# A change to a kernel

A Trainium2 kernel in Tile for eight cores. Each change is traced through the code before it is run; then its result is given, and at the end why.

## The reference

~~~python
import numpy as np
import jax
import jax.numpy as jnp
def _softmax(x, axis=-1):
    return jax.nn.softmax(x, axis=axis)
def _gelu(x):
    return jax.nn.gelu(x, approximate=True)
def _silu(x):
    return jax.nn.silu(x)
def _sigmoid(x):
    return jax.nn.sigmoid(x)
def _layernorm(x, axis=-1, eps=1e-5):
    m = jnp.mean(x, axis=axis, keepdims=True)
    v = jnp.var(x, axis=axis, keepdims=True)
    return (x - m) / jnp.sqrt(v + eps)
def _scatter_add(tgt, idx, src, axis=0):
    return tgt.at[idx].add(src)
def _segment_sum(src, seg, n):
    return jax.ops.segment_sum(src, seg, n)
kernel_name = 'mk_adj_preln_d2_adj_128_77babb'
def setup_float32(seed: int = 0):
    np.random.seed(seed)
    _w = jnp.asarray
    def _rec_inputs():
        import jax
        import jax.numpy as jnp
        _gk = jax.random.key(0)
        x = 7.22e-05 + 1 * jax.random.normal(jax.random.fold_in(_gk, 1), (8, 2048, 128), jnp.float32)
        _a = jax.random.bernoulli(jax.random.fold_in(_gk, 2), 0.0078125, (2048, 2048))
        _a = jnp.logical_or(_a, jnp.swapaxes(_a, -1, -2))
        _a = jnp.logical_or(_a, jnp.eye(2048, dtype=bool))
        _af = _a.astype(jnp.float32)
        _af = _af * jax.random.uniform(jax.random.fold_in(_gk, 3), (2048, 2048), jnp.float32, 0.05, 0.000976562)
        adj = _af
        return x, adj
    x, adj = _rec_inputs()
    def _L0_gnn_setup():
        import jax, jax.numpy as jnp
        import numpy as np
        B, N, F_IN, F_OUT, ORDERS = (32, 2048, 128, 128, 2)
        NUM_MATRICES = 2 * ORDERS + 1
        def _cheb_hops(x0, A, orders):
            hops = []
            x1 = jnp.einsum('bnf,nw->bwf', x0, A)
            hops.append(x1)
            xk_1, xk_2 = (x1, x0)
            for _ in range(2, orders + 1):
                x2 = 2.0 * jnp.einsum('bnf,nw->bwf', xk_1, A) - xk_2
                hops.append(x2)
                xk_1, xk_2 = (x2, xk_1)
            return hops
        key = jax.random.key(0)
        k1, k2, k3, k4, k5 = jax.random.split(key, 5)
        X = jax.random.normal(k1, (B, N, F_IN), dtype=jnp.float32)
        A1 = jax.random.uniform(k2, (N, N), dtype=jnp.float32) * (2.0 / N)
        A2 = jax.random.uniform(k3, (N, N), dtype=jnp.float32) * (2.0 / N)
        stdv = 1.0 / np.sqrt(F_OUT)
        Theta1 = jax.random.uniform(k4, (F_IN * NUM_MATRICES, F_OUT), dtype=jnp.float32, minval=-stdv, maxval=stdv)
        bias = jax.random.uniform(k5, (F_OUT,), dtype=jnp.float32, minval=-stdv, maxval=stdv)
        return {'X': X, 'A1': A1, 'A2': A2, 'Theta1': Theta1, 'bias': bias}
    _L0_gnn_all = _L0_gnn_setup()
    _L0_gnn_in = {k: v for k, v in _L0_gnn_all.items() if k in ('Theta1', 'bias', )}
    del _L0_gnn_all
    def _L1_gnn_setup():
        import jax, jax.numpy as jnp
        import numpy as np
        B, N, F_IN, F_OUT = (4, 4096, 128, 128)
        NEG_SLOPE = 0.2
        EDGE_PROB = 0.05
        key = jax.random.key(0)
        kx, ka, kw, ks, kd = jax.random.split(key, 5)
        x = jax.random.normal(kx, (B, N, F_IN), dtype=jnp.float32)
        a = (jax.random.uniform(ka, (N, N)) < EDGE_PROB).astype(jnp.float32)
        a = a.at[jnp.arange(N), jnp.arange(N)].set(1.0)
        bw = float(np.sqrt(6.0 / (F_IN + F_OUT)))
        w = jax.random.uniform(kw, (F_IN, F_OUT), minval=-bw, maxval=bw, dtype=jnp.float32)
        ba = float(np.sqrt(6.0 / (1 + F_OUT)))
        a_src = jax.random.uniform(ks, (F_OUT,), minval=-ba, maxval=ba, dtype=jnp.float32)
        a_dst = jax.random.uniform(kd, (F_OUT,), minval=-ba, maxval=ba, dtype=jnp.float32)
        return {'x': x, 'a': a, 'w': w, 'a_src': a_src, 'a_dst': a_dst}
    _L1_gnn_all = _L1_gnn_setup()
    _L1_gnn_in = {k: v for k, v in _L1_gnn_all.items() if k in ('w', 'a_src', 'a_dst', )}
    del _L1_gnn_all
    return {
        "x": x,
        "adj": adj,
        "L0_gnn_Theta1": _L0_gnn_in["Theta1"],
        "L0_gnn_bias": _L0_gnn_in["bias"],
        "L1_gnn_w": _L1_gnn_in["w"],
        "L1_gnn_a_src": _L1_gnn_in["a_src"],
        "L1_gnn_a_dst": _L1_gnn_in["a_dst"],
    }
def reference_float32(x, adj, L0_gnn_Theta1, L0_gnn_bias, L1_gnn_w, L1_gnn_a_src, L1_gnn_a_dst):
    import jax
    import jax.numpy as jnp
    def _L0_gnn_ref(X, A1, A2, Theta1, bias):
        import jax, jax.numpy as jnp
        import numpy as np
        B, N, F_IN, F_OUT, ORDERS = (32, 2048, 128, 128, 2)
        NUM_MATRICES = 2 * ORDERS + 1
        def _cheb_hops(x0, A, orders):
            hops = []
            x1 = jnp.einsum('bnf,nw->bwf', x0, A)
            hops.append(x1)
            xk_1, xk_2 = (x1, x0)
            for _ in range(2, orders + 1):
                x2 = 2.0 * jnp.einsum('bnf,nw->bwf', xk_1, A) - xk_2
                hops.append(x2)
                xk_1, xk_2 = (x2, xk_1)
            return hops
        xs = [X] + _cheb_hops(X, A1, ORDERS) + _cheb_hops(X, A2, ORDERS)
        x = jnp.stack(xs, axis=2)
        b, n = (X.shape[0], X.shape[1])
        x = x.reshape(b, n, -1)
        out = jax.nn.relu(x @ Theta1 + bias)
        return out
    def _L1_gnn_ref(x, a, w, a_src, a_dst):
        import jax, jax.numpy as jnp
        import numpy as np
        B, N, F_IN, F_OUT = (4, 4096, 128, 128)
        NEG_SLOPE = 0.2
        EDGE_PROB = 0.05
        h = jnp.einsum('bnf,fo->bno', x, w)
        e_src = jnp.einsum('bno,o->bn', h, a_src)
        e_dst = jnp.einsum('bno,o->bn', h, a_dst)
        e = jax.nn.leaky_relu(e_src[:, :, None] + e_dst[:, None, :], negative_slope=NEG_SLOPE)
        mask = (a > 0)[None, :, :]
        e = jnp.where(mask, e, -jnp.inf)
        alpha = jax.nn.softmax(e, axis=-1)
        out = jnp.einsum('bij,bjo->bio', alpha, h)
        return out
    h = jnp.maximum(_layernorm(x, axis=-1), 0.0)
    x = x + _L0_gnn_ref(h, adj, adj, L0_gnn_Theta1, L0_gnn_bias)
    h = jnp.maximum(_layernorm(x, axis=-1), 0.0)
    x = x + _L1_gnn_ref(h, adj, L1_gnn_w, L1_gnn_a_src, L1_gnn_a_dst)
    return x
_drawn_inputs = setup_float32
def setup_float32(seed=0):
    import zlib
    import numpy as np
    out = dict(_drawn_inputs(seed))
    spreads = {}
    factors = {}
    for name, (base, spread) in spreads.items():
        noise = np.random.default_rng([zlib.crc32(name.encode()), seed]).standard_normal(out[name].shape)
        drawn = base * np.exp(spread * noise) if base else spread * noise
        out[name] = jnp.asarray(drawn.astype(out[name].dtype))
    for name, factor in factors.items():
        out[name] = (out[name] * factor).astype(out[name].dtype)
    return out
def setup_inputs():
    return {k: jnp.asarray(v).astype(jnp.bfloat16) for k, v in setup_float32(0).items()}
def reference(**inputs):
    out = reference_float32(**{k: v.astype(jnp.float32) for k, v in inputs.items()})
    return jax.tree.map(lambda v: v.astype(jnp.bfloat16), out)
~~~

## The kernel

This version passes the check below.

~~~python
from concourse import mybir, bass, libnrt
A = mybir.AluOpType
AF = mybir.ActivationFunctionType
BF = mybir.dt.bfloat16
F32 = mybir.dt.float32
E = mybir.EngineType
NB = 16
EPS = 1e-5
def input_shard_spec():
    return {"x": (("core_a", "core_b", "hbm"), None, None)}
def route(arm, dst_rank):
    lg = arm.logical - arm.logical % 8 + dst_rank
    lg %= libnrt.TRN2_NUM_CORES_PER_NODE
    pd = libnrt.logical_to_physical_core_id(lg, arm.node_id_4, trn_type="TRN2")
    ps = arm.pa.phys
    pa = libnrt.PhysicalAddress.from_phys(pd)
    assert pd // 8 == ps // 8
    return pa, libnrt.get_dma_mask_from_physical(ps, pd)
def arrivals(arm, dst_rank):
    n = 0
    base = arm.logical - arm.logical % 8
    pd = libnrt.logical_to_physical_core_id((base + dst_rank) % 128, arm.node_id_4, trn_type="TRN2")
    for r in range(8):
        ps = libnrt.logical_to_physical_core_id((base + r) % 128, arm.node_id_4, trn_type="TRN2")
        n += libnrt.get_dma_mask_from_physical(ps, pd).bit_count()
    return n
def kernel(tc, ins, outs):
    nc = tc.nc
    x, adj = ins["x"], ins["adj"]
    out = outs[0]
    pid = nc.partition_id()
    def rows(ap):
        return ap.rearrange("(c p t) f -> p c t f", c=4, t=4)
    evd = nc.dram_tensor("evd", [4, 8, 128, 512], BF)
    groups = [list(range(8))]
    with tc.sbuf_pool(name="sb", bufs=1) as sb, tc.sbuf_pool(name="wk", bufs=3) as wk, \
            tc.psum_pool(name="pp", bufs=2) as pp:
        xs = sb.tile([128, NB, 128], BF, name="xs")
        a = [sb.tile([128, 2048], BF, name=f"a{k}") for k in range(NB)]
        th = sb.tile([128, 5, 128], BF, name="th")
        wext = sb.tile([128, 129], BF, name="wext")
        bias = sb.tile([128, 128], BF, name="bias")
        nc.vector.memset(bias[:], 0.0)
        zer = sb.tile([128, 512], BF, name="zer")
        nc.vector.memset(zer[:], 0.0)
        one0 = sb.tile([128, 128], BF, name="one0")
        nc.vector.memset(one0[:], 0.0)
        nc.vector.memset(one0[0:1, :], 1.0)
        asd = sb.tile([128, 2, 128], BF, name="asd")
        for c in range(4):
            nc.sync.dma_start(out=xs[:, 4 * c:4 * c + 4, :], in_=rows(x[0])[:, c])
        av = rows(adj)
        for k in range(NB):
            nc.sync.dma_start(out=a[k][:], in_=av[:, k // 4, k % 4])
        nc.sync.dma_start(out=th[:], in_=ins["L0_gnn_Theta1"].rearrange("(m f) o -> f m o", m=5))
        nc.sync.dma_start(out=wext[:, 0:128], in_=ins["L1_gnn_w"][:, :])
        nc.sync.dma_start(out=bias[0:1, :], in_=ins["L0_gnn_bias"].rearrange("(a f) -> a f", a=1))
        nc.sync.dma_start(out=asd[:, 0, :], in_=ins["L1_gnn_a_src"].rearrange("(a f) -> a f", a=1).to_broadcast([128, 128]))
        nc.sync.dma_start(out=asd[:, 1, :], in_=ins["L1_gnn_a_dst"].rearrange("(a f) -> a f", a=1).to_broadcast([128, 128]))
        own = sb.tile([128, 2048], BF, name="own")
        nc.sync.dma_start(out=own[:], in_=adj.rearrange("(s t) w -> s t w", t=4)[bass.ds((pid // 4 + 2) * 128, 128), bass.ds(pid % 4, 1), :]
                          .rearrange("s a w -> s (a w)"))
        idn = sb.tile([128, 128], BF, name="idn")
        nc.gpsimd.memset(idn[:], 0.0)
        nc.gpsimd.affine_select(out=idn[:], in_=idn[:], pattern=[[-1, 128]], compare_op=A.not_equal,
                                fill=1.0, base=0, channel_multiplier=1)
        epst = sb.tile([128, 1], F32, name="epst")
        nc.gpsimd.memset(epst[:], EPS)
        def layernorm(src, dst, nd):
            n = src.shape[1]
            st = wk.tile([128, 4, 6], F32, name="st")
            mv = wk.tile([128, 4, 2], F32, name="mv")
            for t in range(n):
                nc.vector.bn_stats(st[:, t, :], src[:, t, :])
                nc.vector.bn_aggr(mv[:, t, :], st[:, t, :])
            rs = wk.tile([128, 4], F32, name="rs")
            nc.scalar.activation(rs[:, 0:n], mv[:, 0:n, 1], AF.Ln, bias=epst[:])
            nc.scalar.activation(rs[:, 0:n], rs[:, 0:n], AF.Exp, scale=-0.5)
            if nd < n:
                nm = wk.tile([128, 4], F32, name="nm")
                nc.vector.scalar_tensor_tensor(nm[:, nd:n], mv[:, nd:n, 0], -1.0, rs[:, nd:n], A.mult, A.mult)
            if nd:
                tmp = wk.tile([128, 4, 128], BF, name="lnt", bufs=2)
                for t in range(nd):
                    nc.vector.tensor_scalar(tmp[:, t, :], src[:, t, :], mv[:, t, 0:1], rs[:, t:t + 1], A.subtract, A.mult)
                nc.vector.tensor_scalar(dst[:, 0:nd, :], tmp[:, 0:nd, :], 0.0, None, A.max)
            for t in range(nd, n):
                nc.scalar.activation(dst[:, t, :], src[:, t, :], AF.Relu, bias=nm[:, t:t + 1], scale=rs[:, t:t + 1])
        nc.scalar.preload_act_table_set("natural_log_exp_and_others")
        h0 = [sb.tile([128, 4, 128], BF, name=f"h0_{c}") for c in range(4)]
        h0T = [sb.tile([128, 8, 128], BF, name=f"h0T_{c}") for c in range(2)]
        with tc.manual_schedule(engines={mybir.EngineType.Activation}):
            for c in range(4):
                layernorm(xs[:, 4 * c:4 * c + 4, :], h0[c][:], 4 if c == 0 else 2)
        t24 = wk.tile([128, 128], F32, name="t24", bufs=1)
        nc.vector.tensor_tensor(t24[:], th[:, 2, :], th[:, 4, :], A.add)
        thA = sb.tile([128, 128], BF, name="thA")
        nc.vector.tensor_tensor(thA[:], th[:, 0, :], t24[:], A.subtract)
        thB = sb.tile([128, 128], BF, name="thB")
        nc.vector.tensor_tensor(thB[:], th[:, 1, :], th[:, 3, :], A.add)
        thC = sb.tile([128, 128], BF, name="thC")
        nc.vector.tensor_scalar(thC[:], t24[:], 2.0, None, A.mult)
        wa = sb.tile([128, 2], F32, name="wa")
        for q in range(2):
            tmp = wk.tile([128, 128], F32, name="wtmp", bufs=1)
            nc.vector.tensor_tensor(tmp[:], wext[:, 0:128], asd[:, q, :], A.mult)
            nc.vector.reduce_sum(wa[:, q:q + 1], tmp[:], axis=mybir.AxisListType.X)
        nc.vector.tensor_copy(wext[:, 128:129], wa[:, 1:2])
        wsb = sb.tile([128, 128], BF, name="wsb")
        nc.vector.memset(wsb[:], 1.0)
        nc.vector.tensor_scalar(wsb[:], wsb[:], wa[:, 0:1], None, A.mult)
        mA = [[sb.tile([128, 4, 512], BF, name=f"mA{jc}{ic}") for ic in range(2)] for jc in range(4)]
        mB = [sb.tile([128, 8, 512], BF, name=f"mB{jc}") for jc in range(4)]
        wv = [a[k][:].rearrange("p (c q t) -> p c t q", c=4, t=4) for k in range(NB)]
        wo = own[:].rearrange("p (c q t) -> p c t q", c=4, t=4)
        p1T = [sb.tile([128, 512], BF, name=f"p1T{c}") for c in range(4)]
        p1v = [p1T[c][:].rearrange("p (q t) -> p t q", t=4) for c in range(4)]
        with tc.psum_pool(name="p1", bufs=1) as p1:
            acc = [p1.tile([128, 512], F32, name=f"acc{q}") for q in range(4)]
            for w in range(10):
                nc.tensor.matmul(acc[w % 4][:], lhsT=zer[:, 0:128], rhs=zer[:], start=True, stop=True)
            for k in range(NB):
                for q in range(4):
                    nc.tensor.matmul(acc[q][:], lhsT=h0[k // 4][:, k % 4, :], rhs=a[k][:, 512 * q:512 * q + 512],
                                     start=(k == 0), stop=(k == NB - 1))
                if k < 8 and k % 2 == 1:
                    for jc in range(4):
                        pt = pp.tile([128, 4, 256], BF, name="pt")
                        for t in range(4):
                            for kk in range(2):
                                nc.tensor.transpose(pt[:, t, 128 * kk:128 * kk + 128], wv[k - 1 + kk][:, jc, t, :], idn[:])
                        i0 = 128 * ((k - 1) % 4)
                        nc.vector.tensor_scalar(mA[jc][k // 4][:, :, i0:i0 + 256], pt[:], 0.0, None, A.is_gt)
                if k in (9, 11):
                    h = (k - 9) // 2
                    pt = pp.tile([128, 8, 128], BF, name="pt")
                    for j in range(8):
                        nc.tensor.transpose(pt[:, j, :], h0[2 * h + j // 4][:, j % 4, :], idn[:])
                    nc.scalar.copy(h0T[h][:], pt[:])
            ms = tc.manual_schedule(engines={E.PE, E.DVE, E.Activation, E.Pool})
            ms.__enter__()
            evac = [nc.vector.tensor_copy, nc.scalar.copy]
            Z = h0
            pz = [None] * 4
            def zin(c):
                pz[c] = pp.tile([128, 4, 128], F32, name="pz")
                for t in range(4):
                    nc.tensor.matmul(pz[c][:, t, :], lhsT=h0T[c // 2][:, 4 * (c % 2) + t, :], rhs=thB[:], start=True, stop=False)
                    nc.tensor.matmul(pz[c][:, t, :], lhsT=p1v[c][:, t, :], rhs=thC[:], start=False, stop=True)
            for q in range(4):
                evac[q % 2](p1T[q][:], acc[q][:])
            for c in range(4):
                zin(c)
                evac[c % 2](Z[c][:], pz[c][:])
        cc_cm = tc.collective(replica_groups=groups, shared_outs=[m[:] for m in mB] + [evd[:, :, :, :]], sems=8)
        cc = cc_cm.__enter__()
        mo = [sb.tile([128, 512], BF, name=f"mo{jc}") for jc in range(4)]
        def own_half(h):
            pt = pp.tile([128, 8, 128], BF, name="pt")
            for j in range(8):
                nc.tensor.transpose(pt[:, j, :], wo[:, 2 * h + j // 4, j % 4, :], idn[:])
            for g in range(2):
                nc.vector.tensor_scalar(mo[2 * h + g][:].rearrange("p (a b) -> p a b", a=4), pt[:, 4 * g:4 * g + 4, :], 0.0, None, A.is_gt)
                jc = 2 * h + g
                cc.remote_dma_broadcast_einops(mB[jc][:], mo[jc][:], remote_sem=cc.sems[jc], repeat="R p f -> S p R f")
        x1 = [sb.tile([128, 4, 128], F32, name=f"x1_{c}") for c in range(4)]
        hh = [sb.tile([128, 4, 129], BF, name=f"hh{c}") for c in range(4)]
        dq = [sb.tile([128, 4], F32, name=f"dq{c}") for c in range(4)]
        dv = [sb.tile([128, 4], F32, name=f"dv{c}") for c in range(4)]
        r = own[:].rearrange("p (a b) -> p a b", a=4)
        h2T = [p1T[c][:].rearrange("p (a b) -> p a b", a=4) for c in range(4)]
        pzs, lns, sd = {}, {}, {}
        def hop2(g, lo, hi):
            c, h = g // 2, g % 2
            if lo == 0:
                pzs[g] = pp.tile([128, 2, 128], F32, name="pz")
            for m in range(lo, hi):
                t, k = 2 * h + m // 18, m % 18
                o = pzs[g][:, m // 18, :]
                if k < NB:
                    nc.tensor.matmul(o, lhsT=wv[k][:, c, t, :], rhs=Z[k // 4][:, k % 4, :], start=(k == 0), stop=False)
                elif k == NB:
                    nc.tensor.matmul(o, lhsT=h0T[c // 2][:, 4 * (c % 2) + t, :], rhs=thA[:], start=False, stop=False)
                else:
                    nc.tensor.matmul(o, lhsT=one0[:], rhs=bias[:], start=False, stop=True)
        def xv(g):
            return x1[g // 2][:, 2 * (g % 2):2 * (g % 2) + 2, :]
        def post1(g):
            nc.vector.scalar_tensor_tensor(xv(g), pzs[g][:], 0.0, xs[:, 2 * g:2 * g + 2, :], A.max, A.add)
            st = wk.tile([128, 4, 6], F32, name="st")
            mv = wk.tile([128, 4, 2], F32, name="mv")
            for t in range(2):
                nc.vector.bn_stats(st[:, t, :], xv(g)[:, t, :])
            for t in range(2):
                nc.vector.bn_aggr(mv[:, t, :], st[:, t, :])
            rs = wk.tile([128, 4], F32, name="rs")
            nc.scalar.activation(rs[:, 0:2], mv[:, 0:2, 1], AF.Ln, bias=epst[:])
            nc.scalar.activation(rs[:, 0:2], rs[:, 0:2], AF.Exp, scale=-0.5)
            lns[g] = mv, rs
        def post2(g):
            mv, rs = lns[g]
            nm = wk.tile([128, 4], F32, name="nm")
            nc.vector.scalar_tensor_tensor(nm[:, 0:2], mv[:, 0:2, 0], -1.0, rs[:, 0:2], A.mult, A.mult)
            h2 = wk.tile([128, 2, 128], BF, name="h2", bufs=3)
            for t in range(2):
                nc.scalar.activation(h2[:, t, :], xv(g)[:, t, :], AF.Relu, bias=nm[:, t:t + 1], scale=rs[:, t:t + 1])
            lns[g] = h2
        def post3(g):
            c, h = g // 2, g % 2
            pt = pp.tile([128, 2, 128], BF, name="pt")
            for t in range(2):
                nc.tensor.transpose(pt[:, t, :], lns[g][:, t, :], idn[:])
            nc.scalar.copy(h2T[c][:, 2 * h:2 * h + 2, :], pt[:])
        def post4(g):
            c, h = g // 2, g % 2
            b = slice(2 * h, 2 * h + 2)
            ps = pp.tile([128, 258], F32, name="ps", tag="pt")
            for t in range(2):
                nc.tensor.matmul(ps[:, 256 + t:257 + t], lhsT=h2T[c][:, 2 * h + t, :], rhs=wext[:, 128:129], start=True, stop=True)
            nc.tensor.matmul(ps[:, 0:256], lhsT=wsb[:], rhs=h2T[c][:, b, :].rearrange("p a b -> p (a b)"), start=True, stop=True)
            ph = pp.tile([128, 2, 128], F32, name="ph", tag="pt")
            for t in range(2):
                nc.tensor.matmul(ph[:, t, :], lhsT=h2T[c][:, 2 * h + t, :], rhs=wext[:, 0:128], start=True, stop=True)
            nc.scalar.activation(dq[c][:, b], ps[:, 256:258], AF.Exp, scale=0.8)
            nc.scalar.activation(r[:, c, 256 * h:256 * h + 256], ps[:, 0:256], AF.Exp, scale=0.8)
            nc.scalar.activation(dv[c][:, b], ps[:, 256:258], AF.Exp, scale=0.2)
            sd[g] = ph
        def post5(g):
            c, h = g // 2, g % 2
            b = slice(2 * h, 2 * h + 2)
            for t in range(2):
                nc.scalar.activation(hh[c][:, 2 * h + t, 0:128], sd[g][:, t, :], AF.Copy, scale=dv[c][:, 2 * h + t:2 * h + t + 1])
            nc.scalar.copy(hh[c][:, b, 128], dv[c][:, b])
        spare = []
        def ts(jc, j0, j1, ics):
            nj, w = j1 - j0, 512 * len(ics)
            tt = spare.pop() if spare else wk.tile([128, 2048], BF, name="tt", bufs=6)[:]
            tt = tt[:, 0:nj * w].rearrange("p (j w) -> p j w", j=nj)
            rr = r[:, ics[0]:ics[-1] + 1, :].rearrange("p a b -> p (a b)")
            for t in range(nj):
                nc.vector.tensor_scalar(tt[:, t, :], rr, dq[jc][:, j0 + t:j0 + t + 1], 1.0, A.mult, A.max)
            return jc, j0, j1, ics, tt
        def tm(h, eng=None):
            jc, j0, j1, ics, tt = h
            for n, ic in enumerate(ics):
                w = tt[:, :, 512 * n:512 * n + 512]
                if ic < 2:
                    m = mA[jc][ic][:, j0:j1, :]
                else:
                    m = mB[jc][:, 4 * (ic - 2):4 * (ic - 2) + 4, 128 * j0:128 * j1].rearrange("p i (j b) -> p i j b", j=j1 - j0)
                    w = w.rearrange("p j (i b) -> p i j b", i=4)
                (eng or nc.vector).tensor_tensor(m, m, w, A.mult)
        def P(jc, jb, ic, ib):
            if ic < 2:
                return mA[jc][ic][:, jb, 128 * ib:128 * ib + 128]
            return mB[jc][:, 4 * (ic - 2) + ib, 128 * jb:128 * jb + 128]
        pg = {}
        done = {}
        def gat(ic, jcs, p2):
            if ic not in pg:
                pool, tag = [(p2, "pg0"), (p2, "pg1"), (pp, "pz"), (pp, "pt")][ic]
                pg[ic] = [pool.tile([128, 2, 129], F32, name=f"pg{ic}_{h}", tag=tag) for h in range(2)]
                done[ic] = 0
                for h in range(2):
                    nc.tensor.matmul(pg[ic][h][:].rearrange("p a b -> p (a b)"), lhsT=zer[:, 0:128], rhs=zer[:, 0:258],
                                     start=True, stop=False, skip_group_check=True)
            for jc in jcs:
                done[ic] += 1
                for jb in range(4):
                    for t in range(4):
                        nc.tensor.matmul(pg[ic][t // 2][:, t % 2, :], lhsT=P(jc, jb, ic, t), rhs=hh[jc][:, jb, :],
                                         start=False, stop=(done[ic] == 4 and jb == 3), skip_group_check=True)
        res = {}
        def fin(ic):
            res[ic] = wk.tile([128, 4, 128], BF, name="res", bufs=4)
            for h in range(2):
                rc = wk.tile([128, 2], F32, name="rc")
                nc.vector.reciprocal(rc[:], pg[ic][h][:, :, 128])
                for t in range(2):
                    nc.vector.scalar_tensor_tensor(res[ic][:, 2 * h + t, :], pg[ic][h][:, t, 0:128], rc[:, t:t + 1],
                                                   x1[ic][:, 2 * h + t, :], A.mult, A.add)
        ov = out[:, :, :].rearrange("r (c p t) f -> c r p (t f)", c=4, t=4)
        def send(ics):
            for arm in tc.SwitchCoreId([mybir.EngineType.Pool], n=256):
                pa, mask = route(arm, 0)
                for ic in ics:
                    cc.remote_dma(evd[ic, arm.logical % 8], res[ic][:].rearrange("p a b -> p (a b)"),
                                  remote_sem=cc.sems[4 + ic], pid=pa.pnc, routing_id=pa.rid, dma_engine_mask=mask)
                if arm.logical % 8 == 0:
                    for ic in ics:
                        cc.wait_inc(cc.sems[4 + ic], arrivals(arm, 0), acquire=[evd[ic]])
            for ic in ics:
                nc.sync.dma_start(out=ov[ic], in_=evd[ic], cond=pid == 0)
        with tc.psum_pool(name="p2", bufs=2) as p2:
            PL = nc.gpsimd
            hop2(0, 0, 36)
            post1(0)
            own_half(0)
            own_half(1)
            hop2(1, 0, 36)
            post2(0)
            post1(1)
            hop2(2, 0, 6)
            post3(0)
            hop2(2, 6, 18)
            post4(0)
            post2(1)
            post5(0)
            hop2(2, 18, 36)
            post1(2)
            hop2(3, 0, 6)
            post3(1)
            hop2(3, 6, 18)
            post4(1)
            post2(2)
            post5(1)
            hop2(3, 18, 36)
            tm(ts(0, 0, 4, [0]), PL)
            post1(3)
            hop2(4, 0, 6)
            post3(2)
            hop2(4, 6, 18)
            post4(2)
            post2(3)
            post5(2)
            hop2(4, 18, 36)
            tm(ts(1, 0, 2, [0]))
            post1(4)
            hop2(5, 0, 6)
            post3(3)
            hop2(5, 6, 18)
            post4(3)
            post2(4)
            post5(3)
            hop2(5, 18, 36)
            tm(ts(1, 0, 4, [1]), PL)
            post1(5)
            hop2(6, 0, 6)
            post3(4)
            hop2(6, 6, 18)
            post4(4)
            tm(ts(1, 2, 4, [0]))
            post2(5)
            post5(4)
            hop2(6, 18, 36)
            tm(ts(0, 0, 4, [1]), PL)
            post1(6)
            hop2(7, 0, 6)
            post3(5)
            hop2(7, 6, 18)
            post4(5)
            e1 = ts(2, 0, 2, [0, 1])
            post2(6)
            post5(5)
            tm(e1)
            hop2(7, 18, 36)
            post1(7)
            for jc in range(4):
                cc.wait_inc(cc.sems[jc], 16, acquire=[mB[jc][:]])
            gat(0, [0], p2)
            post3(6)
            gat(0, [1], p2)
            gat(1, [], p2)
            post4(6)
            post2(7)
            post5(6)
            spare.extend(a[k][:] for k in range(NB))
            tm(ts(0, 0, 4, [2]), PL)
            tm(ts(2, 2, 4, [0, 1]))
            gat(1, [0, 1], p2)
            post3(7)
            gat(0, [2], p2)
            post4(7)
            post5(7)
            gat(1, [2], p2)
            tm(ts(1, 0, 4, [2]))
            tm(ts(0, 0, 4, [3]), PL)
            tm(ts(2, 0, 4, [2]))
            tm(ts(3, 0, 2, [0, 1]))
            tm(ts(3, 2, 4, [0, 1]))
            gat(2, [1, 0, 2], p2)
            gat(0, [3], p2)
            gat(1, [3], p2)
            e1 = ts(3, 0, 2, [2, 3])
            fin(0)
            send([0])
            fin(1)
            send([1])
            tm(e1)
            tm(ts(3, 2, 4, [2, 3]))
            gat(2, [3], p2)
            e1 = ts(1, 0, 4, [3])
            fin(2)
            send([2])
            tm(e1)
            tm(ts(2, 0, 4, [3]))
            gat(3, [0, 3, 1, 2], p2)
            fin(3)
            send([3])
        ms.__exit__(None, None, None)
        cc_cm.__exit__(None, None, None)
~~~

## The check

Each version is built for the chip and then run in the instruction-level simulator with its race detector on. The run must end, and the outputs must be finite and agree with the reference within bounds. A version can fail by a data race, a semaphore race, a deadlock, NaN or inf, wrong values, a read of memory that it has not written, or a refusal by the build. The simulator fills memory that was never written with NaN and refuses most reads of bytes that still belong to an earlier tile. Tile gives a tile its slot at its first write; tiles of one tag take their slots in the order in which the code first writes them, while other ready work may be reordered; a deadlock over slots is found when the kernel is built. The race detector takes semaphore waits and drains, with what follows from them, as order. Queue order serves between TensorE's matmuls and transposes, except in the row-tile case below; on another engine it does not order a compute instruction's write after an earlier compute instruction's read, whatever the distance. It also counts as data races, when nothing orders them, two engines on one PSUM bank and 32-partition quadrant, reads included; two matmuls from different row tiles of one tiling mode into one bank and quadrant; and two Pool instructions in which different Q7 cores both read or both write the same 16 partitions, the cores being counted from each operand's start partition. A wait on an engine's compute instruction covers its earlier compute instructions. Most reads of SBUF or PSUM bytes last written under another tensor's name are refused, padding included.

## Change 1, to the kernel above

~~~diff
--- before.py
+++ after.py
@@ -52,7 +52,8 @@
         av = rows(adj)
         for k in range(NB):
             nc.sync.dma_start(out=a[k][:], in_=av[:, k // 4, k % 4])
-        nc.sync.dma_start(out=th[:], in_=ins["L0_gnn_Theta1"].rearrange("(m f) o -> f m o", m=5))
+            if k == 12:
+                nc.sync.dma_start(out=th[:], in_=ins["L0_gnn_Theta1"].rearrange("(m f) o -> f m o", m=5))
         nc.sync.dma_start(out=wext[:, 0:128], in_=ins["L1_gnn_w"][:, :])
         nc.sync.dma_start(out=bias[0:1, :], in_=ins["L0_gnn_bias"].rearrange("(a f) -> a f", a=1))
         nc.sync.dma_start(out=asd[:, 0, :], in_=ins["L1_gnn_a_src"].rearrange("(a f) -> a f", a=1).to_broadcast([128, 128]))
@@ -100,15 +101,6 @@
         nc.vector.tensor_tensor(thB[:], th[:, 1, :], th[:, 3, :], A.add)
         thC = sb.tile([128, 128], BF, name="thC")
         nc.vector.tensor_scalar(thC[:], t24[:], 2.0, None, A.mult)
-        wa = sb.tile([128, 2], F32, name="wa")
-        for q in range(2):
-            tmp = wk.tile([128, 128], F32, name="wtmp", bufs=1)
-            nc.vector.tensor_tensor(tmp[:], wext[:, 0:128], asd[:, q, :], A.mult)
-            nc.vector.reduce_sum(wa[:, q:q + 1], tmp[:], axis=mybir.AxisListType.X)
-        nc.vector.tensor_copy(wext[:, 128:129], wa[:, 1:2])
-        wsb = sb.tile([128, 128], BF, name="wsb")
-        nc.vector.memset(wsb[:], 1.0)
-        nc.vector.tensor_scalar(wsb[:], wsb[:], wa[:, 0:1], None, A.mult)
         mA = [[sb.tile([128, 4, 512], BF, name=f"mA{jc}{ic}") for ic in range(2)] for jc in range(4)]
         mB = [sb.tile([128, 8, 512], BF, name=f"mB{jc}") for jc in range(4)]
         wv = [a[k][:].rearrange("p (c q t) -> p c t q", c=4, t=4) for k in range(NB)]
@@ -142,27 +134,49 @@
             evac = [nc.vector.tensor_copy, nc.scalar.copy]
             Z = h0
             pz = [None] * 4
-            def zin(c):
+            def zB(c):
                 pz[c] = pp.tile([128, 4, 128], F32, name="pz")
                 for t in range(4):
-                    nc.tensor.matmul(pz[c][:, t, :], lhsT=h0T[c // 2][:, 4 * (c % 2) + t, :], rhs=thB[:], start=True, stop=False)
-                    nc.tensor.matmul(pz[c][:, t, :], lhsT=p1v[c][:, t, :], rhs=thC[:], start=False, stop=True)
+                    nc.tensor.matmul(pz[c][:, t, :], lhsT=h0T[c // 2][:, 4 * (c % 2) + t, :], rhs=thB[:], start=True, stop=False,
+                                     skip_group_check=True)
+            def zC(c):
+                for t in range(4):
+                    nc.tensor.matmul(pz[c][:, t, :], lhsT=p1v[c][:, t, :], rhs=thC[:], start=False, stop=True,
+                                     skip_group_check=True)
+                evac[c % 2](Z[c][:], pz[c][:])
+            own_t = []
+            def own_half(h):
+                pt = pp.tile([128, 8, 128], BF, name="pt")
+                for j in range(8):
+                    nc.tensor.transpose(pt[:, j, :], wo[:, 2 * h + j // 4, j % 4, :], idn[:])
+                own_t.append(pt)
             for q in range(4):
                 evac[q % 2](p1T[q][:], acc[q][:])
-            for c in range(4):
-                zin(c)
-                evac[c % 2](Z[c][:], pz[c][:])
+            zB(0)
+            zB(1)
+            own_half(0)
+            zC(0)
+            zC(1)
+            zB(2)
+            zB(3)
+            zC(2)
+            zC(3)
+            own_half(1)
         cc_cm = tc.collective(replica_groups=groups, shared_outs=[m[:] for m in mB] + [evd[:, :, :, :]], sems=8)
         cc = cc_cm.__enter__()
         mo = [sb.tile([128, 512], BF, name=f"mo{jc}") for jc in range(4)]
-        def own_half(h):
-            pt = pp.tile([128, 8, 128], BF, name="pt")
-            for j in range(8):
-                nc.tensor.transpose(pt[:, j, :], wo[:, 2 * h + j // 4, j % 4, :], idn[:])
-            for g in range(2):
-                nc.vector.tensor_scalar(mo[2 * h + g][:].rearrange("p (a b) -> p a b", a=4), pt[:, 4 * g:4 * g + 4, :], 0.0, None, A.is_gt)
-                jc = 2 * h + g
-                cc.remote_dma_broadcast_einops(mB[jc][:], mo[jc][:], remote_sem=cc.sems[jc], repeat="R p f -> S p R f")
+        for jc in range(4):
+            nc.vector.tensor_scalar(mo[jc][:].rearrange("p (a b) -> p a b", a=4), own_t[jc // 2][:, 4 * (jc % 2):4 * (jc % 2) + 4, :], 0.0, None, A.is_gt)
+            cc.remote_dma_broadcast_einops(mB[jc][:], mo[jc][:], remote_sem=cc.sems[jc], repeat="R p f -> S p R f")
+        wa = sb.tile([128, 2], F32, name="wa")
+        for q in range(2):
+            tmp = wk.tile([128, 128], F32, name="wtmp", bufs=1)
+            nc.vector.tensor_tensor(tmp[:], wext[:, 0:128], asd[:, q, :], A.mult)
+            nc.vector.reduce_sum(wa[:, q:q + 1], tmp[:], axis=mybir.AxisListType.X)
+        nc.vector.tensor_copy(wext[:, 128:129], wa[:, 1:2])
+        wsb = sb.tile([128, 128], BF, name="wsb")
+        nc.vector.memset(wsb[:], 1.0)
+        nc.vector.tensor_scalar(wsb[:], wsb[:], wa[:, 0:1], None, A.mult)
         x1 = [sb.tile([128, 4, 128], F32, name=f"x1_{c}") for c in range(4)]
         hh = [sb.tile([128, 4, 129], BF, name=f"hh{c}") for c in range(4)]
         dq = [sb.tile([128, 4], F32, name=f"dq{c}") for c in range(4)]
@@ -194,11 +208,11 @@
             for t in range(2):
                 nc.vector.bn_aggr(mv[:, t, :], st[:, t, :])
             rs = wk.tile([128, 4], F32, name="rs")
-            nc.scalar.activation(rs[:, 0:2], mv[:, 0:2, 1], AF.Ln, bias=epst[:])
-            nc.scalar.activation(rs[:, 0:2], rs[:, 0:2], AF.Exp, scale=-0.5)
             lns[g] = mv, rs
         def post2(g):
             mv, rs = lns[g]
+            nc.scalar.activation(rs[:, 0:2], mv[:, 0:2, 1], AF.Ln, bias=epst[:])
+            nc.scalar.activation(rs[:, 0:2], rs[:, 0:2], AF.Exp, scale=-0.5)
             nm = wk.tile([128, 4], F32, name="nm")
             nc.vector.scalar_tensor_tensor(nm[:, 0:2], mv[:, 0:2, 0], -1.0, rs[:, 0:2], A.mult, A.mult)
             h2 = wk.tile([128, 2, 128], BF, name="h2", bufs=3)
@@ -294,87 +308,45 @@
         with tc.psum_pool(name="p2", bufs=2) as p2:
             PL = nc.gpsimd
             hop2(0, 0, 36)
-            post1(0)
-            own_half(0)
-            own_half(1)
-            hop2(1, 0, 36)
-            post2(0)
-            post1(1)
-            hop2(2, 0, 6)
-            post3(0)
-            hop2(2, 6, 18)
-            post4(0)
-            post2(1)
-            post5(0)
-            hop2(2, 18, 36)
-            post1(2)
-            hop2(3, 0, 6)
-            post3(1)
-            hop2(3, 6, 18)
-            post4(1)
-            post2(2)
-            post5(1)
-            hop2(3, 18, 36)
-            tm(ts(0, 0, 4, [0]), PL)
-            post1(3)
-            hop2(4, 0, 6)
-            post3(2)
-            hop2(4, 6, 18)
-            post4(2)
-            post2(3)
-            post5(2)
-            hop2(4, 18, 36)
-            tm(ts(1, 0, 2, [0]))
-            post1(4)
-            hop2(5, 0, 6)
-            post3(3)
-            hop2(5, 6, 18)
-            post4(3)
-            post2(4)
-            post5(3)
-            hop2(5, 18, 36)
-            tm(ts(1, 0, 4, [1]), PL)
-            post1(5)
-            hop2(6, 0, 6)
-            post3(4)
-            hop2(6, 6, 18)
-            post4(4)
-            tm(ts(1, 2, 4, [0]))
-            post2(5)
-            post5(4)
-            hop2(6, 18, 36)
-            tm(ts(0, 0, 4, [1]), PL)
-            post1(6)
-            hop2(7, 0, 6)
-            post3(5)
-            hop2(7, 6, 18)
-            post4(5)
-            e1 = ts(2, 0, 2, [0, 1])
-            post2(6)
-            post5(5)
-            tm(e1)
-            hop2(7, 18, 36)
+            extra = {2: lambda: tm(ts(0, 0, 4, [0]), PL), 3: lambda: tm(ts(1, 0, 2, [0])), 4: lambda: tm(ts(1, 0, 4, [1]), PL),
+                     5: lambda: tm(ts(1, 2, 4, [0])), 6: lambda: tm(ts(0, 0, 4, [1]), PL)}
+            for g in range(7):
+                post1(g)
+                if g > 0:
+                    hop2(g + 1, 0, 3)
+                    post3(g - 1)
+                    hop2(g + 1, 3, 10)
+                    post4(g - 1)
+                    post2(g)
+                    post5(g - 1)
+                    hop2(g + 1, 10, 36)
+                else:
+                    post2(g)
+                    hop2(g + 1, 0, 36)
+                if g in extra:
+                    extra[g]()
             post1(7)
             for jc in range(4):
                 cc.wait_inc(cc.sems[jc], 16, acquire=[mB[jc][:]])
+            post3(6)
             gat(0, [0], p2)
-            post3(6)
-            gat(0, [1], p2)
-            gat(1, [], p2)
             post4(6)
             post2(7)
             post5(6)
+            gat(0, [1], p2)
             spare.extend(a[k][:] for k in range(NB))
             tm(ts(0, 0, 4, [2]), PL)
-            tm(ts(2, 2, 4, [0, 1]))
             gat(1, [0, 1], p2)
             post3(7)
-            gat(0, [2], p2)
+            tm(ts(2, 0, 2, [0, 1]))
+            gat(1, [], p2)
             post4(7)
             post5(7)
+            tm(ts(2, 2, 4, [0, 1]))
+            gat(0, [2], p2)
             gat(1, [2], p2)
+            tm(ts(0, 0, 4, [3]), PL)
             tm(ts(1, 0, 4, [2]))
-            tm(ts(0, 0, 4, [3]), PL)
             tm(ts(2, 0, 4, [2]))
             tm(ts(3, 0, 2, [0, 1]))
             tm(ts(3, 2, 4, [0, 1]))
~~~

### Trace

1. Hunks in order.
 - The DMA into `th` moves into the `a[k]` loop, at `k == 12`.
 - The block for `wa`, `wtmp`, `wext[:, 128:129]` and `wsb` leaves the early part.
 - `zin` splits into `zB` (four matmuls, `start=True, stop=False`) and `zC` (four matmuls, `start=False, stop=True`, then the copy to `Z[c]`), both with `skip_group_check=True`. It touches tag `pz`. `own_half` now only transposes into tag `pt` and keeps both tiles in `own_t`.
 - After the collective opens, four `is_gt` writes fill `mo[jc]` and four broadcasts use `cc.sems[0..3]`. The `wa`/`wsb` block follows.
 - `Ln` and `Exp` on `rs` move from `post1` to `post2`.
 - The main sequence becomes a loop over `g` with `extra`, and the tail's `post`, `gat` and `ts` calls are reordered.

2. The `th` move. `th` is written by one DMA, now queued among the `a` loads. `k == 12` occurs exactly once in `range(16)`. Closed.

3. The moved `wa` block. Does anything read `wsb`, or column 128 of `wext`, before the new place? The first readers are in `post4(0)`, called at `g = 1` of the loop, which comes after the block. `wext[:, 0:128]` and `asd` are DMA-written far earlier. `wtmp` has `bufs=1`: q=1 takes the slot after q=0's `reduce_sum`, which precedes it on VectorE. Closed.

4. `zB` and `zC`, run by hand for c = 0. `pz[0]` is [128, 4, 128] fp32, which is 4 × 512 B = 2048 B per partition, exactly one PSUM bank. The output slices t = 0..3 are columns 0-127, 128-255, 256-383 and 384-511 of that one bank, on all four quadrants.
 - `zB(0)`, t=0: `start=True` clears the bits of the whole bank, writes columns 0-127 and sets their bits.
 - t=1: `start=True` clears the whole bank again, so the bits of columns 0-127 go clear while their data stays. Bits 128-255 become set.
 - t=2: again a clear; only bits 256-383 are set.
 - t=3: again a clear; only bits 384-511 are set.

5. Question: does the zero region really reach the other slices? The Trainium skill's PSUM page says a first matmul's clear covers the whole 2 KiB bank holding the output, whichever bytes the matmul writes, over the quadrants written. It adds that a second group opened with `start=True` in the same bank and quadrant makes the first group's next matmul overwrite its partial sum, with no error. Here four groups are open at once in one bank.

6. Following on to `zC(0)`:
 - t=0: `start=False` onto columns 0-127, bits clear. The product `p1v[0][:, 0, :]` with `thC` overwrites; the `h0T` × `thB` term is lost.
 - t=1 and t=2: the same, with bits clear and the term lost.
 - t=3: bits set, so the sum is right.

 The old `zin` closed each t before starting the next: the matmul with `thC` for t came straight after the one with `thB`, so no clear stood between them. `zB(1)` uses the other `pz` slot, a different bank, and neither cures nor worsens this. For c = 1, 2 and 3 the same four starts occur in order, so three quarters of `Z` lacks its `thB` term, on every schedule.

7. Does a check stop it? Both matmuls pass `skip_group_check=True`, as `gat` does in the passing code. There one zeroing `start=True` per bank precedes matmuls that are all `start=False`, so the flag is harmless there; here it only hides the pattern. The memory is written and finite, so no NaN and no unwritten read arise.

8. Size of the error. `thB` is a sum of two blocks drawn within ±0.088, and `h0` is a rectified normalised row with mean near 0.4. Each `h0 @ thB` element is about 0.5. `hop2` sums about 32 neighbours with positive weights, so the per-feature mean survives. It enters `relu` and then `x1`, which is added directly to the output. Such a systematic shift against values near 1 is far above bf16 rounding.

9. Slots around it. `own_half(0)` and `own_half(1)` take the two `pt` slots after the `h0T` copies release them. The next `pt` tile is in `post3(0)`, after the `is_gt` reads. `zB(2)` reuses slot 0 of `pz` after the copy of `zC(0)`, and `zB(3)` after that of `zC(1)`; both copies precede them in the code. No cycle appears. Pool `p1` holds 4 banks and `pp` 4; `p2` takes the 4 that `p1` frees.

10. `Z` is `h0`: `zC` overwrites `h0[c]` after the `acc` matmuls and the `h0` transposes, and `zB` reads `h0T`, not `h0`. Writes to `own` through `r` come in `post4(0)`, after both halves were transposed. Closed.

11. The `rs` move. `rs` is first written in `post2(g)`, in the order g = 0..7; three slots are enough because `post2(g)` finishes with its `rs` before g+3 starts. `mv` stays alive from `post1(g)` to `post2(g)`, with at most one other `mv` between. Closed.

12. Loop dependences. `extra[2]` needs `dq[0]` whole and `r[:, 0]`: `post4(1)` runs at g = 2, before it. `extra[3]` needs `dq[1]` columns 0-1, from `post4(2)` at g = 3. `extra[4]` needs g = 2 and 3: `post4(3)` at g = 4. At the tail, `gat(1, [0, 1])` follows `extra[4]` and `extra[6]`, and `gat(0, [2])` follows both halves of `ts(2, ...)`. The later `gat(1, [])` adds nothing. After `spare.extend` twelve `ts` calls draw on sixteen buffers, and all `hop2` reads of `a` come earlier in the code. Closed.

13. Weighing. The only fault found is the loss of partial sums in `zB`/`zC`. It is certain on every order, is silent at build, and is reached through legal, finite writes. The forecast is a run that ends with finite but wrong outputs.

Verdict before the run: it gives wrong values (chance of passing: 3 in 100).

### Result

The version gave wrong values.

~~~text
AssertionError: relative error 2.065895e-01 > 2e-2
assert 0.2065894722087869 < 0.02
~~~

## Trying a fix

Steps 4 to 6 found this fault: the four `start=True` matmuls of `zB` leave only t=3 its `thB` term, whence the relative error 2.065895e-01 against 2e-2. The repair needs one clear per bank; a zeroing matmul before unstarted ones supplies it, as `gat` does.

~~~diff
--- before.py
+++ after.py
@@ -137,6 +137,8 @@
             def zB(c):
                 pz[c] = pp.tile([128, 4, 128], F32, name="pz")
+                nc.tensor.matmul(pz[c][:].rearrange("p a b -> p (a b)"), lhsT=zer[:, 0:128], rhs=zer[:], start=True, stop=False,
+                                 skip_group_check=True)
                 for t in range(4):
-                    nc.tensor.matmul(pz[c][:, t, :], lhsT=h0T[c // 2][:, 4 * (c % 2) + t, :], rhs=thB[:], start=True, stop=False,
+                    nc.tensor.matmul(pz[c][:, t, :], lhsT=h0T[c // 2][:, 4 * (c % 2) + t, :], rhs=thB[:], start=False, stop=False,
                                      skip_group_check=True)
             def zC(c):
~~~

The zeroing matmul writes 512 fp32 columns, exactly the bank of `pz[c]`, and sets every bit, so all eight later matmuls add to zero or to the partial sum. Both slots of `pz` stay as they were, and no tile is added. PE is under the manual schedule, so the order holds. The remaining risk is a second fault in the reordered tail that the wrong values hid; its reads and slots follow their writers and releases. Chance of passing: 94 in 100.

The patched version passed the check.

The pass confirms that one clear per bank of `pz`, followed by accumulating matmuls, gives right values; the patched version was not run on a chip. It cures the fault and keeps the split into `zB` and `zC` with the reordering. It costs four more matmuls over zeros, one for each `c`, where a single clear by the t=0 matmul would suffice by the rule. No other place needs mending.

## Why change 1 failed

By the Trainium skill's PSUM page, a matmul with `start=True` clears the written-bits, not the data, of its whole bank in the quadrants it writes, and a later matmul without it overwrites where the bit is clear. Before the change, `zin` ran the `thC` matmul of each t before the next clear. The page reports this as measured on trn2 and silent, so a chip would give wrong numbers too.

The trace in hindsight. The forecast was right. Steps 4 to 6 decided it.

Step 12's twelve `ts` calls after `spare.extend` hold on a recount, and so do step 9's four plus four banks: `acc` has four, `pz` and `pt` two each.

Step 8's size of the error was an estimate; the run settled that the loss exceeds the bound. The doubts closed in steps 9 to 12 fit the patched version's pass, since the patch changes only the matmuls inside `zB` and leaves the tiles, slots and call order alone.

To carry over. When a change splits accumulation groups so that several are open at once in one 2 KiB bank, replay the written-bits matmul by matmul. No `start=True` may be issued in a bank and quadrant while another group there still has matmuls to add; a group that opens in that time begins without it, on columns whose bits are clear or whose data is zero. A build that succeeds with `skip_group_check=True` does not show that this holds.
